# A change to a kernel

A Trainium2 kernel in raw Bass for eight cores. Each change is traced through the code before it is run; then its result is given, and at the end why.

## The inputs

From the reference program:

~~~python
kernel_name = 'mk_seq_postln_d1_jaxref_1024_2afbf0'
def setup_inputs(seed: int = 0):
    np.random.seed(seed)
    _w = jnp.asarray
    def _L0_attn_setup():
        import jax, jax.numpy as jnp
        import numpy as np
        EPS = 1e-06
        N_HEADS = 16
        def elu_feature_map(x):
            return jax.nn.elu(x) + 1.0
        key = jax.random.key(seed)
        ks = jax.random.split(key, 5)
        B, S, D = (4, 4096, 1024)
        scale = 1.0 / np.sqrt(D)
        x = jax.random.normal(ks[0], (B, S, D), dtype=jnp.float32)
        Wq = jax.random.normal(ks[1], (D, D), dtype=jnp.float32) * scale
        Wk = jax.random.normal(ks[2], (D, D), dtype=jnp.float32) * scale
        Wv = jax.random.normal(ks[3], (D, D), dtype=jnp.float32) * scale
        Wo = jax.random.normal(ks[4], (D, D), dtype=jnp.float32) * scale
        return {'x': x, 'Wq': Wq, 'Wk': Wk, 'Wv': Wv, 'Wo': Wo}
    _L0_attn_in = _L0_attn_setup()
    def _L0_ffn_setup():
        import jax, jax.numpy as jnp
        import numpy as np
        DIM = 1024
        HIDDEN = 3072
        SCALE = 1.0 / 127.0
        def _dequant(w_int, dtype):
            return w_int.astype(dtype) * jnp.asarray(SCALE, dtype)
        key = jax.random.key(seed)
        k_x, k_g, k_u, k_d = jax.random.split(key, 4)
        x = jax.random.normal(k_x, (4, 2048, DIM), dtype=jnp.float32)
        w_gate = jax.random.randint(k_g, (HIDDEN, DIM), -127, 128, dtype=jnp.int32)
        w_up = jax.random.randint(k_u, (HIDDEN, DIM), -127, 128, dtype=jnp.int32)
        w_down = jax.random.randint(k_d, (DIM, HIDDEN), -127, 128, dtype=jnp.int32)
        return {'x': x, 'w_gate': w_gate, 'w_up': w_up, 'w_down': w_down}
    _L0_ffn_in = _L0_ffn_setup()
    _d = {
        "L0_attn_x": _L0_attn_in["x"],
        "L0_attn_Wq": _L0_attn_in["Wq"],
        "L0_attn_Wk": _L0_attn_in["Wk"],
        "L0_attn_Wv": _L0_attn_in["Wv"],
        "L0_attn_Wo": _L0_attn_in["Wo"],
        "L0_ffn_w_gate": _L0_ffn_in["w_gate"],
        "L0_ffn_w_up": _L0_ffn_in["w_up"],
        "L0_ffn_w_down": _L0_ffn_in["w_down"],
    }
    _x0 = _d["L0_attn_x"]
    _d["L0_attn_x"] = jax.random.normal(jax.random.fold_in(jax.random.key(seed), 1), (16, 2048, 1024), dtype=_x0.dtype)
    del _x0
    return _d
~~~

## The kernel

This version passes the check below. Parts that the changes do not touch are left out, as marked.

~~~python
import contextlib
import numpy as np
import concourse.bass as bass
import concourse.mybir as mybir
from concourse.bass_utils import run_bass_kernel_spmd
F32 = mybir.dt.float32
BF16 = mybir.dt.bfloat16
I32 = mybir.dt.int32
AF = mybir.ActivationFunctionType
ALU = mybir.AluOpType
AXX = mybir.AxisListType.X
NCORES = 8
SEQ = 2048
NSEQ = 2
D = 1024
KT = 8
H = 16
HD = 64
FF = 3072
NM = 24
NPAIR = NM // 2
TOKENS = NSEQ * SEQ
NTILE = TOKENS // 512
NCH = TOKENS // 128
SCH = SEQ // 128
NPASS = 4
CPP = NCH // NPASS
UNITS = 2 * NPAIR
INV127 = 1.0 / 127.0
EPS_ATTN = 1e-6
EPS_LN = 1e-5
A11, A22, SUM_D, SUM_R, SUM_T, DIF_L, DIF_R = range(7)
class Signals:
    def __init__(self, nc, stack, counts):
        self.nc, self.stack, self.counts = nc, stack, counts
        self.sems, self.now, self.passed = {}, {}, {}
    def sem(self, name):
        if name not in self.sems:
            self.sems[name] = self.stack.enter_context(self.nc.semaphore(name))
            self.now[name] = 0
        return self.sems[name]
    def then_inc(self, inst, name, key, by=1):
        inst.then_inc(self.sem(name), by)
        self.now[name] += by
        self.counts[name, key] = self.now[name]
    def wait_all(self, eng, name):
        self.sem(name)
        if self.now[name]:
            self.wait_ge(eng, name, ("all", self.now[name]))
    def wait_ge(self, eng, name, key):
        value = key[1] if isinstance(key, tuple) and key[0] == "all" else self.counts.get((name, key), 1)
        covered = self.passed.setdefault(id(eng), {})
        if covered.get(name, 0) < value:
            covered[name] = value
            eng.wait_ge(self.sem(name), value)
def projection_ring():
# ... lines 57 to 60 left out
    for i in range(SCH):
        order += [("K", SCH + i), ("V", SCH + i)]
        if i == 0:
            order.append(("S", 0))
        order.append(("Q", i))
        if i in WO_A2:
            order.append(("W", (0, WO_A2[i])))
        if i in O_A2:
            order.append(("O", O_A2[i]))
    for i in range(SCH):
        order.append(("Q", SCH + i))
        if i == 0:
            order.append(("S", 1))
        if i in WO_A3:
            order.append(("W", (1, WO_A3[i])))
    return order
WO_A2 = {i: i - 4 for i in range(4, 12)}
WO_A3 = {i: i - 8 for i in range(8, 16)}
O_A2 = {13: 0, 15: 1}
O_A3 = {2: 2, 4: 3, 6: 4, 8: 5, 10: 6, 12: 7}
T_A3 = {11: 0, 13: 1, 15: 2}
EARLY_UNITS = list(range(4, UNITS)) + [0, 1, 2, 3]
UNITS_A1 = {c: EARLY_UNITS[c - 8] for c in range(8, SCH)}
UNITS_A2 = {i: EARLY_UNITS[8 + i] for i in range(SCH)}
RING = projection_ring()
RING_POS = {what: n for n, what in enumerate(RING)}
FREED = {"K": "k_feat", "V": "v_copied", "Q": "q_feat", "S": "ksum_bc", "W": "w_evicted", "O": "o_sum"}
STAGE = (("D", 0), ("O", 0), ("O", 1), ("D", 1), ("O", 2), ("D", 2), ("O", 3), ("D", 3),
         ("O", 4), ("D", 4), ("O", 5), ("T", 0), ("D", 5), ("O", 6), ("T", 1), ("O", 7),
         ("D", 6), ("T", 2), ("T", 3), ("D", 7))
PRODUCTS = (("m3", 0, A11, "diff"), ("m2", 1, SUM_R, "b11"), ("m1", 2, SUM_D, "sum_d"),
            ("m6", 3, DIF_L, "sum_t"), ("m5", 0, SUM_T, "b22"), ("m4", 1, A22, "dif_l"),
            ("m7", 2, DIF_R, "sum_r"))
def emit(counts):
    nc = bass.Bass("TRN2", target_bir_lowering=False,
                   detect_race_conditions=False, dynamic_dma_scratch_size=2048)
    x_hbm = nc.dram_tensor("x", [TOKENS, D], F32, kind="ExternalInput")
    xt_hbm = nc.dram_tensor("xt", [NTILE, 128, KT * 512], F32, kind="ExternalInput")
    w_hbm = {n: nc.dram_tensor(n + "_t", [KT, 128, D], F32, kind="ExternalInput")
             for n in ("wk", "wv", "wq", "wo")}
    gu_hbm = nc.dram_tensor("gu", [UNITS, 128, 2048], I32, kind="ExternalInput")
    wd_hbm = nc.dram_tensor("wdi", [NM // 4, 128, 4 * D], I32, kind="ExternalInput")
    out_hbm = nc.dram_tensor("out", [TOKENS, D], F32, kind="ExternalOutput")
    gus_hbm = nc.dram_tensor("gus", [UNITS, 128, 7 * 512], BF16)
    kvwo_hbm = nc.dram_tensor("kvwo", [NSEQ, KT, 128, D], BF16)
    q_hbm = nc.dram_tensor("qs", [NCH, 128, D], BF16)
    with contextlib.ExitStack() as ctx:
        E = ctx.enter_context
        S = Signals(nc, ctx, counts)
        @contextlib.contextmanager
        def overlay():
            with contextlib.ExitStack() as st:
                yield lambda *a: st.enter_context(nc.sbuf_tensor(*a))
        with overlay() as A:
            wk = A("wk", [128, KT, D], BF16)
            wv = A("wv", [128, KT, D], BF16)
            wo = A("wo", [128, KT, D], BF16)
# ... lines 118 to 123 left out
        h = E(nc.sbuf_tensor("h", [128, NM, 1024], BF16))
# ... lines 125 to 127 left out
        wd = E(nc.sbuf_tensor("wd", [128, NM, D], BF16))
        with overlay() as A:
            kvwo_r = A("kvwo_r", [128, 7, D], BF16)
        gu_ring = E(nc.sbuf_tensor("gu_ring", [128, 4, 7 * 512], BF16))
# ... lines 132 to 134 left out
        tsum = E(nc.sbuf_tensor("tsum", [128, 5, 4, 512], BF16))
# ... lines 136 to 138 left out
        ln1T = E(nc.sbuf_tensor("ln1T", [128, KT, 1024], BF16))
# ... lines 140 to 145 left out
        ln1_bf = E(nc.sbuf_tensor("ln1_bf", [128, 10, D], BF16))
        with overlay() as A:
            xT67 = A("xT67", [128, 2, KT, 512], BF16)
            x_f = A("x_f", [128, 2, D], F32)
            q_in = A("q_in", [128, 2, D], BF16)
        with overlay() as A:
            A("gap_p", [128, 2, D], BF16)
            dres = A("dres", [128, 2, D], F32)
        silu = E(nc.sbuf_tensor("silu", [128, 4, 512], BF16))
        tmp_u = E(nc.sbuf_tensor("tmp_u", [128, 6, 512], F32))
        tmp_g = E(nc.sbuf_tensor("tmp_g", [128, 6, 512], F32))
        with overlay() as A:
            kvwo_l = A("kvwo_l", [128, D], BF16)
        q_tm = E(nc.sbuf_tensor("q_tm", [128, 3, D], BF16))
        zq = E(nc.sbuf_tensor("zq", [128, H, HD + 1], F32))
        ksum = E(nc.sbuf_tensor("ksum", [128, D], BF16))
        ones = E(nc.sbuf_tensor("ones", [128, 128], F32))
        zr = E(nc.sbuf_tensor("zr", [128, 2, 2, H], F32))
        eps = E(nc.sbuf_tensor("eps", [128, 1], F32))
        stats = E(nc.sbuf_tensor("stats", [128, 8, 8], F32))
        ps0 = E(nc.psum_tensor("ps0", [128, 1024], F32))
        ps1 = E(nc.psum_tensor("ps1", [128, 1024], F32))
        ps2 = E(nc.psum_tensor("ps2", [128, 1024], F32))
        ps3 = E(nc.psum_tensor("ps3", [128, 1024], F32))
        xT = ([xT03[:, t, :, :] for t in range(4)] + [xT45[:, t, :, :] for t in range(2)]
              + [xT67[:, t, :, :] for t in range(2)])
        kvbd = (kvbd0, kvbd1)
# ... lines 173 to 183 left out
        def ring_bank(kind, key):
            if (kind, key) == ("K", 3):
                return ps0
            return (ps1, ps2, ps3)[RING_POS[kind, key] % 3]
        def k_slot(c):
            return k_early[:, c - 4, :] if 4 <= c < 8 else k_tm[:, c % 4, :]
        def o_bank(P, k):
            if P == 0:
                return ring_bank("O", k) if ("O", k) in RING_POS else ps0
            return (ps2, ps3)[k % 2]
        def q_slot(i):
            if i % 5 < 3:
                return q_tm[:, i % 5, :]
            return k_early[:, i % 5 - 1, :] if i < SCH else q_ext1[:, i % 5 - 3, :]
        def unit_blocks(u):
            return gu_ring[:, u % 4, :].rearrange("p (b c) -> p b c", b=7)
        def zq_slot(i):
            return zq_ext if i >= SCH and i % 2 else zq
        def d_bank(k):
            return (ps1, ps0)[k % 2]
        def kvwo_of(P, pair):
            if P == 0:
                return wo[:, pair, :]
            return kvwo_r[:, pair, :] if pair < 7 else kvwo_l[:]
        def ln1_of(P, k):
            return ln1_bf[:, (P * CPP + k) % 10, :]
        def tensor_program(t):
            def ring_free(kind, key):
                n = RING_POS[kind, key]
                if n >= 3:
                    was, of = RING[n - 3]
                    S.wait_ge(t, FREED[was], (0, of) if was == "O" else of)
            def head():
                for j in range(KT):
                    S.wait_ge(t, f"x0_ld{j}", 0)
                    S.wait_ge(t, f"wk_ld{j}", 0)
                    for c in range(4):
                        for hl in range(2):
                            mm = t.matmul(ring_bank("K", c)[:, hl * 512:(hl + 1) * 512],
                                          xT[0][:, j, c * 128:(c + 1) * 128],
                                          wk[:, j, hl * 512:(hl + 1) * 512],
                                          start=(j == 0), stop=(j == KT - 1))
                        if j == KT - 1:
                            S.then_inc(mm, "k_proj", c)
            def project(kind, c, w, done):
                tile, tok = c // 4, (c % 4) * 128
                if tile == 1:
                    S.wait_ge(t, f"x1_ld{tok // 256}", 0)
                elif tile > 1:
                    S.wait_ge(t, f"xT{tile}_ld", 0)
                if kind == "Q":
                    S.wait_ge(t, "wq_ld", 0)
                ring_free(kind, c)
                bank = ring_bank(kind, c)
                for j in range(KT):
                    if kind == "V" and c == 0:
                        S.wait_ge(t, f"wv_ld{j}", 0)
                    for hl in range(2):
                        mm = t.matmul(bank[:, hl * 512:(hl + 1) * 512],
                                      xT[tile][:, j, tok:tok + 128],
                                      w[:, j, hl * 512:(hl + 1) * 512],
                                      start=(j == 0), stop=(j == KT - 1))
# ... lines 246 to 260 left out
            def kv_wo(s, p):
                ring_free("W", (s, p))
                S.wait_ge(t, "kvbd_made", s)
                S.wait_ge(t, "wo_ld" if s == 0 else f"wo_b_ld{p}", 0)
                for hl in range(2):
                    mm = t.matmul(ring_bank("W", (s, p))[:, hl * 512:(hl + 1) * 512],
                                  kvbd[s][:, p, :], wos[s][:, p, hl * 512:(hl + 1) * 512],
                                  start=True, stop=True)
                S.then_inc(mm, "w_prod", (s, p))
            def k_sum(s):
                ring_free("S", s)
                S.wait_ge(t, "ones_set", 0)
                S.wait_ge(t, "k_summed", s * SCH + SCH - 1)
                for hl in range(2):
                    mm = t.matmul(ring_bank("S", s)[:, hl * 512:(hl + 1) * 512], ones[:],
                                  ksum_acc[:, hl * 512:(hl + 1) * 512], start=True, stop=True)
                S.then_inc(mm, "s_prod", s)
            def o_proj(P, k):
                if P > 0:
                    S.wait_ge(t, "kvwo_ld", P)
                S.wait_ge(t, f"q_ld{k % 2}", (P, k))
                if P == 0:
                    S.wait_ge(t, "w_evicted", (0, 7))
                    if ("O", k) in RING_POS:
                        ring_free("O", k)
                    else:
                        S.wait_ge(t, "kvbd_made", 1)
                        S.wait_ge(t, "o_sum", (0, k - 1))
                elif k >= 2:
                    S.wait_ge(t, "o_sum", (P, k - 2))
                elif k == 0:
                    S.wait_ge(t, "silu21", (P - 1, NPAIR - 1))
                    S.wait_ge(t, "h21", (P - 1, NPAIR - 1))
                else:
                    S.wait_ge(t, "c11", (P - 1, NPAIR - 1, 1))
                bank = o_bank(P, k)
                for p in range(KT):
                    w = kvwo_of(P, p)
                    for hl in range(2):
                        mm = t.matmul(bank[:, hl * 512:(hl + 1) * 512],
                                      q_in[:, k % 2, p * 128:(p + 1) * 128],
                                      w[:, hl * 512:(hl + 1) * 512],
                                      start=(p == 0), stop=(p == KT - 1))
                S.then_inc(mm, "o_proj", (P, k))
            def bank_ready(P, pair, m, mat):
                if pair > 0:
                    prev = (P, pair - 1)
                    if m == "m3":
                        S.wait_ge(t, "c12", prev + (mat,))
                        S.wait_ge(t, "silu12" if mat == 0 else "h12", prev)
                    elif m == "m2":
                        S.wait_ge(t, "e1", prev + (mat,))
                        S.wait_ge(t, "silu21" if mat == 0 else "h21", prev)
                    elif m == "m1":
                        S.wait_ge(t, "c11", prev + (mat,))
                    elif m == "m6":
                        S.wait_ge(t, "c22", prev + (mat,))
                elif P == 0:
# ... lines 319 to 321 left out
                    elif m == "m6":
                        S.wait_ge(t, "o_sum", (0, 7))
                else:
                    if m == "m3":
                        S.wait_ge(t, "d_sum", (P - 1, 6))
# ... lines 327 to 332 left out
            def gate_up(P, pair):
# ... lines 334 to 336 left out
                for m, b, block, operand in PRODUCTS:
                    for mat in range(2):
                        slot = pair % 2 * 2 + mat
                        u = 2 * pair + mat
                        if P == 0 and pair < 2:
                            S.wait_ge(t, f"unit_sum{slot}", u)
                        else:
                            S.wait_ge(t, f"gu_ld{slot}", (P, pair))
                        if m in ("m3", "m2", "m1", "m6"):
# ... lines 346 to 399 left out
            for i in range(SCH):
# ... lines 401 to 405 left out
                if i in WO_A2:
                    kv_wo(0, WO_A2[i])
                if i in O_A2:
                    o_proj(0, O_A2[i])
                kv_product(SCH + i - 1)
            for i in range(SCH):
# ... lines 412 to 415 left out
                if i in WO_A3:
                    kv_wo(1, WO_A3[i])
                if i in O_A3:
                    o_proj(0, O_A3[i])
            for P in range(NPASS):
                for pair in range(NPAIR):
                    gate_up(P, pair)
                for what, k in STAGE:
                    if what == "D":
                        down(P, k)
                    elif what == "O" and P + 1 < NPASS:
                        o_proj(P + 1, k)
        def query_norm(eng, i):
            S.wait_ge(eng, "z_inv", i)
            q3 = q_slot(i).rearrange("p (h e) -> p h e", h=H)
            zi = zr[:, i % 2, 1, :]
            S.then_inc(eng.tensor_tensor(q3, q3, zi.unsqueeze(2).broadcast_to([128, H, HD]),
                                         ALU.mult), "q_norm", i)
        def vector_program(v):
            def key_feature(c):
                S.wait_ge(v, "k_exp", c)
                S.then_inc(v.scalar_tensor_tensor(k_slot(c), ring_bank("K", c)[:], 0.0,
                                                  k_slot(c), ALU.max, ALU.add),
                           "k_feat", c)
            def query_feature(i):
                S.wait_ge(v, "q_exp", i)
                S.then_inc(v.scalar_tensor_tensor(q_slot(i), ring_bank("Q", i)[:], 0.0,
                                                  q_slot(i), ALU.max, ALU.add),
                           "q_feat", i)
            def query_inverse(i):
                zs, zi = zr[:, i % 2, 0, :], zr[:, i % 2, 1, :]
                S.wait_ge(v, "zq", i)
                if i >= 2:
                    S.wait_ge(v, "q_norm", i - 2)
                S.then_inc(v.tensor_reduce(zs, zq_slot(i)[:], AXX, ALU.add), "z_sum", i)
                S.wait_ge(v, "z_sum", i)
                S.then_inc(v.reciprocal(zi, zs), "z_inv", i)
            def make_kvbd(s):
                if s == 1:
                    S.wait_ge(v, "v_proj", NCH - 1)
                S.then_inc(v.memset(kvbd[s][:], 0.0), "kvbd_zero", s)
                S.wait_ge(v, "kvbd_zero", s)
                S.wait_ge(v, "kv_prod", s * SCH + SCH - 1)
                acc = ps0[:].rearrange("p (c d) -> p c d", c=KT)
                v.tensor_copy(kvbd[s][0:64, :, 0:64], acc[0:64, :, 0:64])
                S.then_inc(v.tensor_copy(kvbd[s][64:128, :, 64:128], acc[64:128, :, 64:128]),
                           "kvbd_made", s)
            def unit_sums(u):
                b = unit_blocks(u)
                S.wait_ge(v, f"unit_ld{u % 4}", u)
                S.wait_ge(v, f"unit_half{u % 4}", u)
                v.tensor_tensor(b[:, SUM_D:SUM_R + 1, :], b[:, A11:DIF_L + 1:DIF_L, :],
                                b[:, A22:A22 + 1, :].broadcast_to([128, 2, 512]), ALU.add)
                S.then_inc(v.tensor_tensor(b[:, SUM_T, :], b[:, A11, :], b[:, DIF_R, :],
                                           ALU.add), "unit_part", u)
                S.wait_ge(v, "unit_part", u)
                S.then_inc(v.tensor_tensor(b[:, DIF_L:DIF_R + 1, :], b[:, DIF_L:DIF_R + 1, :],
                                           b[:, A11:A22 + 1, :], ALU.subtract),
                           f"unit_sum{u % 4}", u)
            def moments(what, key, slot, first):
                st = stats[:, slot, :]
                if first:
                    S.then_inc(v.tensor_scalar(st[:, 2:3], st[:, 0:1], -1.0 / D, None, ALU.mult),
                               f"{what}_nm", key)
                    S.wait_ge(v, f"{what}_nm", key)
                    S.then_inc(v.tensor_tensor(st[:, 3:4], st[:, 2:3], st[:, 2:3], ALU.mult),
                               f"{what}_msq", key)
                    return
                S.wait_ge(v, f"{what}_msq", key)
                S.wait_ge(v, f"{what}_sq", key)
                S.then_inc(v.scalar_tensor_tensor(st[:, 4:5], st[:, 1:2], 1.0 / D, st[:, 3:4],
                                                  ALU.mult, ALU.subtract), f"{what}_var", key)
            def o_residual(P, k):
                S.wait_ge(v, "o_proj", (P, k))
                S.wait_ge(v, f"x_ld{k % 2}", (P, k))
                S.then_inc(v.scalar_tensor_tensor(x_f[:, k % 2, :], o_bank(P, k)[:], 1.0,
                                                  x_f[:, k % 2, :], ALU.mult, ALU.add,
                                                  accum_out=stats[:, k % 4, 0:1]),
                           "o_sum", (P, k))
                S.wait_ge(v, "o_sum", (P, k))
                moments("o", (P, k), k % 4, True)
            def d_residual(P, k):
                S.wait_ge(v, "d_proj", (P, k))
                if k >= 2:
                    S.wait_ge(v, f"out{k % 2}", (P, k - 2))
                else:
                    S.wait_ge(v, "h11", (P, NPAIR - 1))
                    S.wait_ge(v, "fsum", (P, NPAIR - 1, 1))
                S.then_inc(v.scalar_tensor_tensor(dres[:, k % 2, :], d_bank(k)[:],
                                                  INV127 * INV127, ln1_of(P, k),
# ... lines 506 to 510 left out
                moments("d", (P, k), 4 + k % 4, False)
            def token_sums(P, k):
                lo, hi = slice(k * 128, (k + 1) * 128), slice((k + 4) * 128, (k + 5) * 128)
                b11, b12 = ln1T[:, 0:4, lo], ln1T[:, 0:4, hi]
                b21, b22 = ln1T[:, 4:8, lo], ln1T[:, 4:8, hi]
                S.wait_ge(v, f"ln1T{k % 2}", (P, k))
                S.wait_ge(v, f"ln1T{k % 2}", (P, k + 4))
                if P > 0:
                    S.wait_ge(v, "m7", (P - 1, NPAIR - 1, 1))
                elif k == 0:
                    S.wait_ge(v, "q_proj", 23)
                    S.wait_ge(v, "qT1", 13)
                    S.wait_ge(v, "qT0", 14)
                v.tensor_tensor(tsum[:, 0, :, lo], b11, b22, ALU.add)
                v.tensor_tensor(tsum[:, 1, :, lo], b12, b22, ALU.subtract)
                v.tensor_tensor(tsum[:, 2, :, lo], b21, b11, ALU.subtract)
                v.tensor_tensor(tsum[:, 3, :, lo], b11, b12, ALU.add)
                S.then_inc(v.tensor_tensor(tsum[:, 4, :, lo], b21, b22, ALU.add),
                           "t_sum", (P, k))
            def ff_diff(P, pair, mat):
                w = tmp[mat]
                S.wait_ge(v, "c3", (P, pair, mat))
                S.wait_ge(v, "m2", (P, pair, mat))
                if pair > 0:
                    S.wait_ge(v, "fsum", (P, pair - 1, mat))
                S.then_inc(v.tensor_tensor(w[:, DIFF, :], w[:, C3, :], bank_b[mat],
                                           ALU.subtract), "diff", (P, pair, mat))
            def ff_ysum(P, pair, mat):
                w = tmp[mat]
                S.wait_ge(v, "m1", (P, pair, mat))
                S.wait_ge(v, "diff", (P, pair, mat))
                if pair > 0:
                    S.wait_ge(v, "silu22" if mat == 0 else "h22", (P, pair - 1))
                S.then_inc(v.tensor_tensor(w[:, Y, :], bank_c[mat], w[:, DIFF, :], ALU.add),
                           "ysum", (P, pair, mat))
            def ff_c22(P, pair, mat):
                w = tmp[mat]
                S.wait_ge(v, "m6", (P, pair, mat))
                S.wait_ge(v, "ysum", (P, pair, mat))
                S.then_inc(v.tensor_tensor(w[:, Y, :], bank_e[mat], w[:, Y, :], ALU.add),
                           "c22", (P, pair, mat))
            def ff_e1(P, pair, mat):
                w = tmp[mat]
                S.wait_ge(v, "m4", (P, pair, mat))
                S.wait_ge(v, "c12", (P, pair, mat))
                if pair > 0:
                    S.wait_ge(v, "silu11" if mat == 0 else "h11", (P, pair - 1))
                elif P > 0 and mat == 1:
                    S.wait_ge(v, "out1", (P - 1, 7))
                S.then_inc(v.tensor_tensor(w[:, F, :], bank_b[mat], w[:, C12, :],
                                           ALU.subtract), "e1", (P, pair, mat))
            def ff_c11(P, pair, mat):
                w = tmp[mat]
                S.wait_ge(v, "m7", (P, pair, mat))
                S.wait_ge(v, "fsum", (P, pair, mat))
                S.then_inc(v.tensor_tensor(w[:, F, :], bank_c[mat], w[:, F, :], ALU.add),
                           "c11", (P, pair, mat))
            def ff_h12(P, pair):
                S.wait_ge(v, "silu12", (P, pair))
                S.wait_ge(v, "c12", (P, pair, 1))
                if pair == 0:
                    if P > 0:
                        S.wait_ge(v, "d_proj", (P - 1, 7))
                    else:
                        S.wait_ge(v, "o_proj", (0, 7))
                        S.wait_ge(v, "w_prod", (1, 7))
                        S.wait_ge(v, "kvwo_st0", (1, 6))
# ... lines 578 to 583 left out
            def ff_h21(P, pair):
                S.wait_ge(v, "silu21", (P, pair))
                S.then_inc(v.tensor_tensor(h[:, 2 * pair + 1, 0:512], bank_b[1], silu[:, 1, :],
                                           ALU.mult), "h21", (P, pair))
# ... lines 588 to 594 left out
            for i in range(SCH):
# ... lines 596 to 602 left out
                if i > 0:
                    query_inverse(i - 1)
                    query_norm(v, i - 1)
                if i in O_A2:
                    o_residual(0, O_A2[i])
                    moments("o", (0, O_A2[i]), O_A2[i] % 4, False)
            for i in range(SCH):
                query_feature(SCH + i - 1)
                if i == 0:
                    S.wait_ge(v, "v_proj", NCH - 1)
                    S.then_inc(v.memset(zq_ext[:, :, HD:HD + 1], EPS_ATTN), "zq_set", 1)
                if i == 1:
                    make_kvbd(1)
                k = O_A3.get(i - 1)
                if k is not None:
                    o_residual(0, k)
                if i > 0:
                    query_inverse(SCH + i - 2)
                if i == 1:
                    query_norm(v, SCH - 1)
                if k is not None:
                    moments("o", (0, k), k % 4, False)
                if i in T_A3:
                    token_sums(0, T_A3[i])
            query_feature(NCH - 1)
            token_sums(0, 3)
            query_inverse(NCH - 2)
            query_inverse(NCH - 1)
            for P in range(NPASS):
                for pair in range(NPAIR):
                    ff_diff(P, pair, 0)
                    ff_diff(P, pair, 1)
                    ff_ysum(P, pair, 0)
                    ff_ysum(P, pair, 1)
                    ff_c22(P, pair, 0)
                    ff_c22(P, pair, 1)
                    ff_e1(P, pair, 0)
                    ff_h12(P, pair)
                    ff_e1(P, pair, 1)
                    ff_h21(P, pair)
                    ff_c11(P, pair, 0)
                    ff_c11(P, pair, 1)
                for what, k in STAGE:
# ... lines 646 to 650 left out
                    elif what == "T" and P + 1 < NPASS:
                        token_sums(P + 1, k)
        def scalar_program(a):
            def key_exp(c):
# ... lines 655 to 666 left out
            def value_copy(c):
                S.wait_ge(a, "v_proj", c)
                if c >= 4:
                    S.wait_ge(a, "kv_prod", c - 4)
                S.then_inc(a.activation(v_tm[:, c % 4, :], ring_bank("V", c)[:], AF.Copy),
                           "v_copied", c)
            def query_exp(i):
# ... lines 674 to 678 left out
                elif i == 3:
                    S.wait_ge(a, "k_summed", 7)
                neg = neg0 if i < SCH else neg1
                if i > SCH:
                    S.wait_ge(a, "q_exp", i - 1)
# ... lines 684 to 689 left out
            def ksum_copy(s):
                S.wait_ge(a, "s_prod", s)
                if s == 1:
                    S.wait_ge(a, "zq", SCH - 1)
                S.then_inc(a.activation(ksum[:], ring_bank("S", s)[:], AF.Copy), "ksum_bc", s)
            def kvwo_evict(s, p):
                S.wait_ge(a, "w_prod", (s, p))
                S.then_inc(a.activation(wos[s][:, p, :], ring_bank("W", (s, p))[:], AF.Copy),
                           "w_evicted", (s, p))
            def inv_std(what, key, st):
                S.wait_ge(a, f"{what}_var", key)
                S.wait_ge(a, "eps_set", 0)
                S.then_inc(a.activation(st[:, 5:6], st[:, 4:5], AF.Ln, bias=eps[:]),
                           f"{what}_log", key)
                S.wait_ge(a, f"{what}_log", key)
                S.then_inc(a.activation(st[:, 6:7], st[:, 5:6], AF.Exp, scale=-0.5),
                           f"{what}_rstd", key)
                S.wait_ge(a, f"{what}_rstd", key)
                S.then_inc(a.activation(st[:, 7:8], st[:, 2:3], AF.Copy, scale=st[:, 6:7]),
                           f"{what}_shift", key)
                S.wait_ge(a, f"{what}_shift", key)
            def o_square(P, k):
                st = stats[:, k % 4, :]
                S.wait_ge(a, "o_sum", (P, k))
                n = P * CPP + k
                if n == 0:
                    S.wait_ge(a, "w_prod", (0, 7))
                elif n == 6:
                    S.wait_ge(a, "s_prod", 1)
                if n >= 10:
                    S.wait_ge(a, f"ln1T{(n - 10) % 2}", ((n - 10) // CPP, (n - 10) % CPP))
                    S.wait_ge(a, "d_normed", ((n - 10) // CPP, (n - 10) % CPP))
                S.then_inc(a.activation(ln1_of(P, k), x_f[:, k % 2, :], AF.Square,
                                        accum_out=st[:, 1:2]), "o_sq", (P, k))
            def o_norm(P, k):
                st = stats[:, k % 4, :]
                inv_std("o", (P, k), st)
                S.then_inc(a.activation(ln1_of(P, k), x_f[:, k % 2, :], AF.Identity,
                                        scale=st[:, 6:7], bias=st[:, 7:8]), "o_normed", (P, k))
            def d_norm(P, k):
                st = stats[:, 4 + k % 4, :]
                S.wait_ge(a, "d_sum", (P, k))
                S.then_inc(a.activation(ln1_of(P, k), dres[:, k % 2, :], AF.Square,
                                        accum_out=st[:, 1:2]), "d_sq", (P, k))
                inv_std("d", (P, k), st)
                S.then_inc(a.activation(dres[:, k % 2, :], dres[:, k % 2, :], AF.Identity,
                                        scale=st[:, 6:7], bias=st[:, 7:8]), "d_normed", (P, k))
                S.wait_ge(a, "d_normed", (P, k))
                tok = (P * CPP + k) * 128
                S.wait_all(a, f"out{k % 2}")
                S.then_inc(a.dma_start(out_hbm[tok:tok + 128, :], dres[:, k % 2, :]),
                           f"out{k % 2}", (P, k), 16)
            def ff_c3(P, pair, mat):
                S.wait_ge(a, "m3", (P, pair, mat))
                if pair > 0:
                    S.wait_ge(a, "diff", (P, pair - 1, mat))
                elif P == 0:
                    S.wait_ge(a, "o_normed", (0, 7))
                    S.wait_ge(a, "q_proj", NCH - 1)
                elif mat == 0:
                    S.wait_ge(a, "o_normed", (P, 7))
                else:
                    S.wait_ge(a, "out0", (P - 1, 6))
                S.then_inc(a.activation(tmp[mat][:, C3, :], bank_a[mat], AF.Copy),
                           "c3", (P, pair, mat))
            def ff_c12(P, pair, mat):
                S.wait_ge(a, "m5", (P, pair, mat))
                if pair > 0:
                    S.wait_ge(a, "e1", (P, pair - 1, mat))
                S.then_inc(a.activation(tmp[mat][:, C12, :], bank_a[mat], AF.Copy),
                           "c12", (P, pair, mat))
            def ff_silu12(P, pair):
                if pair > 0:
                    S.wait_ge(a, "h12", (P, pair - 1))
                S.then_inc(a.activation(silu[:, 0, :], bank_a[0], AF.Silu, scale=INV127),
                           "silu12", (P, pair))
            def ff_silu21(P, pair):
                S.wait_ge(a, "e1", (P, pair, 0))
                if pair > 0:
                    S.wait_ge(a, "h21", (P, pair - 1))
                S.then_inc(a.activation(silu[:, 1, :], bank_b[0], AF.Silu, scale=INV127),
                           "silu21", (P, pair))
            def ff_silu22(P, pair):
                S.wait_ge(a, "c22", (P, pair, 0))
                if pair > 0:
                    S.wait_ge(a, "h22", (P, pair - 1))
                S.then_inc(a.activation(silu[:, 2, :], tmp_g[:, Y, :], AF.Silu, scale=INV127),
                           "silu22", (P, pair))
            def ff_silu11(P, pair):
                S.wait_ge(a, "c11", (P, pair, 0))
                if pair > 0:
                    S.wait_ge(a, "h11", (P, pair - 1))
                S.then_inc(a.activation(silu[:, 3, :], tmp_g[:, F, :], AF.Silu, scale=INV127),
                           "silu11", (P, pair))
            S.wait_ge(a, "eps_set", 0)
            a.activation(stats[:, 0, 0:1], eps[:], AF.Exp)
# ... lines 786 to 792 left out
            for i in range(SCH):
# ... lines 794 to 798 left out
                if i in WO_A2:
                    kvwo_evict(0, WO_A2[i])
                if i in O_A2:
                    o_square(0, O_A2[i])
                    o_norm(0, O_A2[i])
            for i in range(SCH):
                query_exp(SCH + i)
                if i == 0:
                    ksum_copy(1)
                k = O_A3.get(i - 1)
                if k is not None:
                    o_square(0, k)
# ... lines 811 to 832 left out
        def gpsimd_program(p):
            def slab(dst, src, name):
                S.wait_all(p, name)
                S.then_inc(p.dma_start(dst, src), name, 0, 16)
            def x_tile(n):
                slab(xT[n].rearrange("p a b -> p (a b)"), xt_hbm[n], f"xT{n}_ld")
            def matrix(dst, name):
                slab(dst[:], w_hbm[name][:].rearrange("j p d -> p j d"), f"{name}_ld")
            def unit_load(u, before):
                if before is not None:
                    S.wait_ge(p, f"unit_st{u % 4}", before)
                    S.wait_ge(p, f"unit_sum{u % 4}", before)
                b = unit_blocks(u)
                S.wait_all(p, f"unit_half{u % 4}")
                S.then_inc(p.dma_start(b[:, DIF_L:DIF_R + 1, :].rearrange("p a b -> p (a b)"),
                                       gu_hbm[u, :, 0:1024]), f"unit_half{u % 4}", u, 16)
                S.wait_all(p, f"unit_ld{u % 4}")
                S.then_inc(p.dma_start(b[:, A11:A22 + 1, :].rearrange("p a b -> p (a b)"),
                                       gu_hbm[u, :, 1024:2048]), f"unit_ld{u % 4}", u, 16)
            def down_load(g):
                if g < 4:
                    S.wait_ge(p, "q_proj", SCH - 1)
                else:
                    S.wait_ge(p, "q_proj", NCH - 1)
                slab(wd[:, 4 * g:4 * g + 4, :].rearrange("p a b -> p (a b)"), wd_hbm[g],
                     f"wd_ld{g}")
            def key_sum(c):
                S.wait_ge(p, "k_feat", c)
                if c % SCH == 0:
                    if c > 0:
                        S.wait_ge(p, "s_prod", 0)
                    S.then_inc(p.tensor_copy(ksum_acc[:], k_slot(c)), "k_summed", c)
                else:
                    S.wait_ge(p, "k_summed", c - 1)
                    S.then_inc(p.tensor_tensor(ksum_acc[:], ksum_acc[:], k_slot(c),
                                               ALU.add), "k_summed", c)
            def query_z(i):
# ... lines 870 to 875 left out
                if i >= SCH:
                    S.wait_ge(p, "v_proj", NCH - 1)
                S.wait_ge(p, "zq_set", 1 if i > SCH else 0)
                S.then_inc(p.tensor_tensor(zq_slot(i)[:, :, 0:HD],
                                           q_slot(i).rearrange("p (h e) -> p h e", h=H),
                                           ksum[:].rearrange("p (h e) -> p h e", h=H),
                                           ALU.mult), "zq", i)
            def ff_h22(P, pair):
                S.wait_ge(p, "silu22", (P, pair))
                S.wait_ge(p, "c22", (P, pair, 1))
                S.wait_ge(p, "h12", (P, 0))
                S.then_inc(p.tensor_tensor(h[:, 2 * pair + 1, 512:1024], tmp_u[:, Y, :],
                                           silu[:, 2, :], ALU.mult), "h22", (P, pair))
            def ff_fsum(P, pair, mat):
                w = tmp[mat]
                S.wait_ge(p, "e1", (P, pair, mat))
                S.wait_ge(p, "diff", (P, pair, mat))
                S.then_inc(p.tensor_tensor(w[:, F, :], w[:, F, :], w[:, DIFF, :], ALU.add),
                           "fsum", (P, pair, mat))
            def ff_h11(P, pair):
                S.wait_ge(p, "silu11", (P, pair))
                S.wait_ge(p, "c11", (P, pair, 1))
                S.then_inc(p.tensor_tensor(h[:, 2 * pair, 0:512], tmp_u[:, F, :], silu[:, 3, :],
                                           ALU.mult), "h11", (P, pair))
            for j in range(KT):
                slab(xT[0][:, j, :], xt_hbm[0, :, j * 512:(j + 1) * 512], f"x0_ld{j}")
                slab(wk[:, j, :], w_hbm["wk"][j], f"wk_ld{j}")
            for n in range(2):
                slab(xT[1][:, :, n * 256:(n + 1) * 256],
                     xt_hbm[1].rearrange("p (a b) -> p a b", a=KT)[:, :, n * 256:(n + 1) * 256],
                     f"x1_ld{n}")
            for j in range(KT):
                slab(wv[:, j, :], w_hbm["wv"][j], f"wv_ld{j}")
            x_tile(2)
            for c in range(SCH):
                if c == 6:
                    x_tile(3)
                elif c == 8:
                    matrix(wq, "wq")
                elif c == 11:
                    x_tile(4)
                elif c == 14:
# ... lines 918 to 921 left out
                elif c >= 9:
                    n = c - 5
                    unit_load(EARLY_UNITS[n], EARLY_UNITS[n - 4] if n >= 4 else None)
            for i in range(SCH):
                if i == 0:
# ... lines 927 to 937 left out
            for i in range(SCH):
                if i - 1 in range(KT):
                    S.wait_ge(p, "k_proj", NCH - 1)
                    slab(wo_b[:, i - 1, :], w_hbm["wo"][i - 1], f"wo_b_ld{i - 1}")
                query_z(SCH + i - 1)
                if i > 1:
# ... lines 944 to 957 left out
        def sync_program(y):
            def unit_store(u):
                S.wait_ge(y, f"unit_sum{u % 4}", u)
                S.wait_all(y, f"unit_st{u % 4}")
                S.then_inc(y.dma_start(gus_hbm[u], gu_ring[:, u % 4, :]), f"unit_st{u % 4}",
                           u, 16)
            def query_turn(i):
                S.wait_ge(y, "q_norm", i)
                if i >= 2:
                    S.wait_ge(y, f"q_st{i % 2}", i - 2)
                S.wait_all(y, f"qT{i % 2}")
                S.then_inc(y.dma_start(qT[:, i % 2, :, :], q_slot(i), transpose=True),
                           f"qT{i % 2}", i, 16)
            def query_store(i):
                S.wait_ge(y, f"qT{i % 2}", i)
                S.wait_all(y, f"q_st{i % 2}")
                S.then_inc(y.dma_start(q_hbm[i], qT[:, i % 2, :, :].rearrange(
                    "p a b -> p (a b)")), f"q_st{i % 2}", i, 16)
            def kvwo_store(s, p):
                S.wait_ge(y, "w_evicted", (s, p))
                S.wait_all(y, f"kvwo_st{p % 2}")
                S.then_inc(y.dma_start(kvwo_hbm[s, p], wos[s][:, p, :]),
                           f"kvwo_st{p % 2}", (s, p), 16)
            def kvwo_load(P):
                s = P * CPP // SCH
                S.wait_ge(y, "kvwo_st0", (s, 6))
                S.wait_ge(y, "kvwo_st1", (s, 7))
                S.wait_all(y, "kvwo_ld")
                S.wait_ge(y, "m7", (P - 1, NPAIR - 2, 1))
                if P == 1:
                    S.wait_ge(y, f"qT{(NCH - 1) % 2}", NCH - 1)
                    S.wait_ge(y, f"qT{(NCH - 2) % 2}", NCH - 2)
                S.wait_ge(y, "o_proj", (P - 1, 7))
                S.wait_all(y, "kvwo_l_ld")
                S.then_inc(y.dma_start(kvwo_l[:], kvwo_hbm[s, 7]), "kvwo_l_ld", P, 16)
                S.wait_ge(y, "kvwo_l_ld", P)
                S.then_inc(y.dma_start(kvwo_r[:], kvwo_hbm[s, 0:7].rearrange(
                    "j p d -> p j d")), "kvwo_ld", P, 16)
            def o_loads(P, k):
                n = P * CPP + k
                if k >= 2:
                    S.wait_ge(y, "o_normed", (P, k - 2))
                    S.wait_ge(y, "o_proj", (P, k - 2))
                elif P > 0:
                    S.wait_ge(y, "fsum", (P - 1, NPAIR - 1, 0))
                    S.wait_ge(y, "silu11", (P - 1, NPAIR - 1))
                    S.wait_ge(y, "silu22", (P - 1, NPAIR - 1))
                S.wait_all(y, f"x_ld{k % 2}")
                S.then_inc(y.dma_start(x_f[:, k % 2, :], x_hbm[n * 128:(n + 1) * 128, :]),
                           f"x_ld{k % 2}", (P, k), 16)
                S.wait_ge(y, f"q_st{n % 2}", n)
                S.wait_all(y, f"q_ld{k % 2}")
                S.then_inc(y.dma_start(q_in[:, k % 2, :], q_hbm[n]), f"q_ld{k % 2}", (P, k), 16)
            def ln1_turn(P, k):
                S.wait_ge(y, "o_normed", (P, k))
                if P > 0:
                    S.wait_ge(y, "m7", (P - 1, NPAIR - 1, 1))
                elif k == 0:
                    S.wait_ge(y, "kv_prod", NCH - 1)
                    S.wait_ge(y, "k_summed", NCH - 1)
                S.wait_all(y, f"ln1T{k % 2}")
                S.then_inc(y.dma_start(ln1T[:, :, k * 128:(k + 1) * 128], ln1_of(P, k),
                                       transpose=True), f"ln1T{k % 2}", (P, k), 16)
            def gu_load(P, pair):
                for mat in range(2):
                    slot = pair % 2 * 2 + mat
                    u = 2 * pair + mat
                    if pair >= 2:
                        S.wait_ge(y, "m7", (P, pair - 2, mat))
                    elif pair == 0:
                        S.wait_ge(y, "o_proj", (P, 7))
                    else:
                        S.wait_ge(y, "m7", (P - 1, NPAIR - 1, mat))
                    S.wait_ge(y, f"unit_st{u % 4}", u)
                    if P == 0 and pair < 4:
                        S.wait_ge(y, f"unit_st{u % 4}", u - 4)
                    S.wait_all(y, f"gu_ld{slot}")
                    S.then_inc(y.dma_start(gu_ring[:, slot, :], gus_hbm[u]), f"gu_ld{slot}",
                               (P, pair), 16)
            for c in UNITS_A1:
                unit_store(UNITS_A1[c])
            for i in range(SCH):
                if i >= 2:
                    query_turn(i - 2)
                if i >= 3:
                    query_store(i - 3)
                if i in UNITS_A2:
                    unit_store(UNITS_A2[i])
                if i - 1 in WO_A2:
                    kvwo_store(0, WO_A2[i - 1])
                if i in (10, 11):
                    o_loads(0, i - 10)
                if i - 1 in O_A2:
                    o_loads(0, O_A2[i - 1] + 2)
            for i in range(SCH):
                query_turn(SCH + i - 2)
                query_store(SCH + i - 3)
                if i == 0:
                    o_loads(0, 3)
                if i == 2:
                    ln1_turn(0, 0)
                    ln1_turn(0, 1)
                if i - 1 in WO_A3:
                    kvwo_store(1, WO_A3[i - 1])
                k = O_A3.get(i - 2)
                if k is not None:
                    if k + 2 < CPP:
                        o_loads(0, k + 2)
                    ln1_turn(0, k)
            kvwo_store(1, WO_A3[SCH - 1])
            query_turn(NCH - 2)
            query_store(NCH - 3)
            query_turn(NCH - 1)
            query_store(NCH - 2)
            query_store(NCH - 1)
            for P in range(NPASS):
                for pair in range(2, NPAIR):
                    gu_load(P, pair)
                if P + 1 < NPASS:
                    kvwo_load(P + 1)
                    gu_load(P + 1, 1)
                    o_loads(P + 1, 0)
                    o_loads(P + 1, 1)
                    for k in range(CPP):
                        ln1_turn(P + 1, k)
                        if k + 2 < CPP:
                            o_loads(P + 1, k + 2)
                    gu_load(P + 1, 0)
            S.wait_ge(y, "out0", (NPASS - 1, 6))
            S.wait_ge(y, "out1", (NPASS - 1, 7))
        with nc.Block() as block:
            block.sync(sync_program)
            block.tensor(tensor_program)
            block.vector(vector_program)
            block.scalar(scalar_program)
            block.gpsimd(gpsimd_program)
    return nc
def build_program():
    counts = {}
    emit(counts)
    return emit(counts)
def _gu_units(wg, wu):
    both = np.stack([wg, wu]).reshape(2, NPAIR, 2, 128, 2, 4, 128)
    blocks = [both[:, :, r, :, c] for r, c in ((1, 0), (0, 1), (0, 0), (1, 1))]
    img = np.stack(blocks)
    return np.ascontiguousarray(img.transpose(2, 1, 5, 0, 4, 3)).reshape(UNITS, 128, 2048)
def kernel(L0_attn_x, L0_attn_Wq, L0_attn_Wk, L0_attn_Wv, L0_attn_Wo,
           L0_ffn_w_gate, L0_ffn_w_up, L0_ffn_w_down):
    X = np.ascontiguousarray(np.asarray(L0_attn_x))
    wd = np.asarray(L0_ffn_w_down)
    imgs = {n + "_t": np.ascontiguousarray(np.asarray(w).T).reshape(KT, 128, D)
            for n, w in (("wq", L0_attn_Wq), ("wk", L0_attn_Wk),
                         ("wv", L0_attn_Wv), ("wo", L0_attn_Wo))}
    imgs["gu"] = _gu_units(np.asarray(L0_ffn_w_gate), np.asarray(L0_ffn_w_up))
# ... lines 1112 to 1125 left out
    for c in range(NCORES):
        out[NSEQ * c:NSEQ * (c + 1)] = np.asarray(
            resu.results[c]["out"]).reshape(NSEQ, SEQ, D)
    return out
~~~

## The check

Each version is built for the chip and then run in the instruction-level simulator with its race detector on. The run must end, and the outputs must be finite and agree with the reference within bounds. A version can fail by a data race, a semaphore race, a deadlock, NaN or inf, wrong values, a read of memory that it has not written, or a refusal by the build. The simulator fills memory that was never written with NaN and refuses most reads of bytes that still belong to an earlier tile.

## Change 1, to the kernel above

~~~diff
--- before.py
+++ after.py
@@ -76,9 +76,9 @@
     return order
 WO_A2 = {i: i - 4 for i in range(4, 12)}
 WO_A3 = {i: i - 8 for i in range(8, 16)}
-O_A2 = {13: 0, 15: 1}
-O_A3 = {2: 2, 4: 3, 6: 4, 8: 5, 10: 6, 12: 7}
-T_A3 = {11: 0, 13: 1, 15: 2}
+O_A2 = {}
+O_A3 = {2 * k: k for k in range(CPP)}
+T_A3 = {12: 0, 13: 1, 14: 2, 15: 3}
 EARLY_UNITS = list(range(4, UNITS)) + [0, 1, 2, 3]
 UNITS_A1 = {c: EARLY_UNITS[c - 8] for c in range(8, SCH)}
 UNITS_A2 = {i: EARLY_UNITS[8 + i] for i in range(SCH)}
@@ -625,7 +625,6 @@
                 if i in T_A3:
                     token_sums(0, T_A3[i])
             query_feature(NCH - 1)
-            token_sums(0, 3)
             query_inverse(NCH - 2)
             query_inverse(NCH - 1)
             for P in range(NPASS):
@@ -1045,18 +1044,13 @@
                     unit_store(UNITS_A2[i])
                 if i - 1 in WO_A2:
                     kvwo_store(0, WO_A2[i - 1])
-                if i in (10, 11):
-                    o_loads(0, i - 10)
+                if i in (14, 15):
+                    o_loads(0, i - 14)
                 if i - 1 in O_A2:
                     o_loads(0, O_A2[i - 1] + 2)
             for i in range(SCH):
                 query_turn(SCH + i - 2)
                 query_store(SCH + i - 3)
-                if i == 0:
-                    o_loads(0, 3)
-                if i == 2:
-                    ln1_turn(0, 0)
-                    ln1_turn(0, 1)
                 if i - 1 in WO_A3:
                     kvwo_store(1, WO_A3[i - 1])
                 k = O_A3.get(i - 2)
@@ -1070,6 +1064,7 @@
             query_turn(NCH - 1)
             query_store(NCH - 2)
             query_store(NCH - 1)
+            ln1_turn(0, CPP - 1)
             for P in range(NPASS):
                 for pair in range(2, NPAIR):
                     gu_load(P, pair)
~~~

### Trace

1. The diff in order.
 - Hunk 1 empties `O_A2`, makes `O_A3 = {0:0, 2:1, 4:2, 6:3, 8:4, 10:5, 12:6, 14:7}` and makes `T_A3 = {12:0, 13:1, 14:2, 15:3}`. It touches `RING`, `RING_POS`, `o_bank`, and the o-projection calls on four engines.
 - Hunk 2 drops the vector call `token_sums(0, 3)` after the loop; it now runs at i = 15.
 - Hunk 3 moves `o_loads(0, 0)` and `o_loads(0, 1)` to i = 14, 15 of the first sync loop (`x_f`, `q_in`, `x_ld*`, `q_ld*`), and drops `o_loads(0, 3)`, `ln1_turn(0, 0)` and `ln1_turn(0, 1)` from the second.
 - Hunk 4 adds `ln1_turn(0, CPP - 1)` after the last `query_store` (`ln1T`, `ln1T1`).

2. Ring. `projection_ring` appends `("O", ...)` in the printed part only under `if i in O_A2:`. With an empty `O_A2`, no such entry is added. The opening lines are left out, but the O entries that the schedule needs come from that branch. Positions after the old O entries shift, and so does `RING_POS % 3`. Every user calls `ring_bank`, and `ring_free` names `RING[n - 3]`, so the bank and its freeing wait shift together. Nothing fails there.

3. Banks of the moved projections. `o_bank(0, k)` returns `ring_bank("O", k) if ("O", k) in RING_POS else ps0`, so all eight k now use `ps0`. Does this hit the second sequence's kv accumulation, read as `acc = ps0[:]...` in `make_kvbd`? `o_proj` takes the else branch and waits `S.wait_ge(t, "kvbd_made", 1)`, which is incremented by the second copy out of `ps0`. The first copy is earlier on the same VectorE FIFO. The wait protects the accumulator.

4. Is `kvbd_made` for s = 1 reachable before the first `o_proj`? TensorE calls `o_proj(0, 0)` at i = 0 of the second loop. The vector program reaches `make_kvbd(1)` at i = 1, after `query_feature(SCH)`, which needs `q_exp` 16. RING puts Q 16 at the start of that loop, but the printed body of the tensor loop is partly left out. Order Q(16), S(1), then o_proj would let this wait be met; nothing more is claimed about the unseen lines.

5. The else branch has another wait: `S.wait_ge(t, "o_sum", (0, k - 1))`. Before the change, what was the smallest k here? k = 0 and 1 were in the ring, so the smallest was k = 2, with key (0, 1). Now k = 0 arrives, with key (0, -1).
 - `wait_ge` computes `value = key[1] if isinstance(key, tuple) and key[0] == "all" else self.counts.get((name, key), 1)`. The key's first element is 0, not "all", so the lookup is `counts.get(("o_sum", (0, -1)), 1)`.
 - Does any `then_inc` record that key? The printed one is in `o_residual`, with `"o_sum", (P, k)`, and k comes from `O_A2`, `O_A3` or `STAGE`, values 0 to 7. No key (0, -1) arises, in the first emit or the second. The default 1 stands.
 - Is the wait suppressed by `covered`? That needs TensorE to have already emitted a wait of at least 1 on `o_sum`. Such a wait, placed before the first o-projection, would block in the same way.
 So the tensor queue holds `o_sum >= 1` ahead of the matmuls of `o_proj(0, 0)`.

6. Who raises `o_sum` from 0? On the vector side the first `o_residual` is at i = 1 (`k = O_A3.get(i - 1)` gives 0). It begins `S.wait_ge(v, "o_proj", (P, k))` with (0, 0). That count is 1, and it is made only by `S.then_inc(mm, "o_proj", (P, k))`, behind the wait of step 5. The chain is closed: TensorE waits for `o_sum` 1, VectorE waits for `o_proj` 1, and each increment is behind the other's wait. VectorE is a strict FIFO. On TensorE the semaphore wait stands ahead of the matmuls in program order; the Trainium skill allows only LDWEIGHTS to be pulled ahead, with matmuls in order. No schedule frees it.

7. Loads for k = 0, 1. `o_loads(0, 0)` at i = 14 waits `q_st0` for chunk 0, and that store was issued at i = 3. `o_loads(0, 1)` at i = 15 waits for chunk 1, issued at i = 4. Both are earlier on the sync queue, and `o_proj` waits `q_ld{k % 2}`. For k = 2, the load at i = 2 of the second loop waits `o_normed` and `o_proj` of k = 0. These lines order the buffers correctly.

8. `token_sums(0, 3)` at vector i = 15 waits `S.wait_ge(v, f"ln1T{k % 2}", (P, k + 4))`, that is `ln1T1` for (0, 7). Odd k = 1, 3, 5, 7 give 16, 32, 48, 64, so the value is 64. Where is `ln1_turn(0, 7)` now? `O_A3.get(i - 2)` reaches 14 only at i = 16, outside the loop, so it is the added call after `query_store(NCH - 1)`.

9. What precedes that added call on sync? `query_turn(NCH - 1)` waits `q_norm` for chunk 31. `query_norm` waits `z_inv` for the same chunk, produced by `query_inverse(NCH - 1)` on VectorE. That call stands after the second loop, hence after `token_sums(0, 3)` at i = 15. VectorE would wait for `ln1T1` = 64, and sync would wait for `q_norm` 31 that depends on VectorE passing. Which engine runs `query_norm(31)` is in left-out lines, yet its wait on `z_inv` 31 holds for any. This is a second cycle, independent of the first. In the earlier kernel `ln1_turn(0, 7)` was issued at i = 14 of the sync loop, before `query_turn(NCH - 1)`.

10. Remaining places. `token_sums(0, 0)` at i = 12 needs `ln1_turn(0, 4)`, at sync i = 10, behind `query_turn(24)`. The vector program does `query_inverse(24)` at i = 10, so that is reachable. `token_sums(0, 1)` at i = 13 needs `ln1_turn(0, 5)` at sync i = 12, behind `query_turn(26)`; `query_inverse(26)` is at vector i = 12. `token_sums(0, 2)` at i = 14 needs (0, 6) at sync i = 14, behind `query_turn(28)`; `query_inverse(28)` is at vector i = 14, before the sums. These would proceed.

11. Weighing. Two cycles follow from printed waits. The first met is at `o_proj(0, 0)`, certain on every schedule: the default count 1 for key (0, -1) makes TensorE wait on its own consumer. The second, at `token_sums(0, 3)`, would stop the kernel even without the first. The parts before the stall show no new unordered access in the printed lines. The forecast is that the run stops with TensorE waiting on `o_sum` and VectorE on `o_proj`.

Verdict before the run: it deadlocks (chance of passing: 2 in 100).

### Result

The version deadlocked.

~~~text
DeadlockException: Deadlock detected!
simulate(): machine quiescent with 5 timeline(s) still parked — deadlock:
  Core 0: DVE waits for PE, PE waits for DVE.
  Core 0: DVE is stuck at I-9026 (EventSemaphore, just before kernel.py:491): o_proj (Sem121) is 0 and must be >= 1. PE I-2582 (Matmult, kernel.py:300) would add 1, but comes 16 instructions after I-2566, where PE is stuck; 31 more instructions would add to it.
  Core 0: PE is stuck at I-2566 (EventSemaphore, just before kernel.py:300): o_sum (Sem183) is 0 and must be >= 1. DVE I-9028 (TensorScalarPtr, kernel.py:491) would add 1, but comes 2 instructions after I-9026, where DVE is stuck; 31 more instructions would add to it.
  Core 0: PL is stuck at I-14304 (EventSemaphore, just before kernel.py:878): z_sum (Sem235) is 15 and must be >= 16. DVE I-9035 (TensorReduce, kernel.py:450) would add 1, but comes 9 instructions after I-9026, where DVE is stuck; 16 more instructions would add to it.
  Core 0: ACT is stuck at I-12098 (EventSemaphore, just before kernel.py:685): q_proj (Sem174) is 17 and must be >= 18. PE I-2599 (Matmult, kernel.py:242) would add 1, but comes 33 instructions after I-2566, where PE is stuck; 14 more instructions would add to it.
  Core 0: SP is stuck at I-211 (EventSemaphore, just before kernel.py:968): q_norm (Sem108) is 15 and must be >= 16. PL I-14312 (TensorTensor, kernel.py:432) would add 1, but comes 8 instructions after I-14304, where PL is stuck; 16 more instructions would add to it.
~~~

## Trying a fix

Steps 5 and 6 found it: `o_sum` is 0 and must be >= 1 at PE I-2566, while DVE I-9026 waits for `o_proj`. Chunk 0 needs no `o_sum` wait. Step 9's second cycle is mended by moving `ln1_turn(0, CPP - 1)` ahead, keeping `T_A3`.

~~~diff
--- before.py
+++ after.py
@@ -286,5 +286,6 @@
                     else:
                         S.wait_ge(t, "kvbd_made", 1)
-                        S.wait_ge(t, "o_sum", (0, k - 1))
+                        if k > 0:
+                            S.wait_ge(t, "o_sum", (0, k - 1))
                 elif k >= 2:
                     S.wait_ge(t, "o_sum", (P, k - 2))
@@ -1059,4 +1060,5 @@
                         o_loads(0, k + 2)
                     ln1_turn(0, k)
+            ln1_turn(0, CPP - 1)
             kvwo_store(1, WO_A3[SCH - 1])
             query_turn(NCH - 2)
@@ -1065,5 +1067,4 @@
             query_store(NCH - 2)
             query_store(NCH - 1)
-            ln1_turn(0, CPP - 1)
             for P in range(NPASS):
                 for pair in range(2, NPAIR):
~~~

`kvbd_made` still guards `ps0` for chunk 0, and `o_sum` guards it for the others. `ln1_turn(0, 7)` then waits only for `o_normed` of chunk 7, which needs vector work ahead of `token_sums(0, 3)`; `ln1T1` still reaches 64. The main risk is left-out first-pass bank waits: `RING` lost two entries, so its last entries use other banks. Left-out scalar waits are a smaller risk. A pass is likely. Chance of passing: 80 in 100.

The patched version passed the check.

The run confirms that the two edits together end the deadlock with correct values; it was a simulator run, not a chip run. No run tested the `ln1_turn` move alone. The forecast's "waits only for `o_normed`" is false: `S.wait_all(y, f"ln1T{k % 2}")` also waits for the earlier odd-chunk turns. The new tables stay; only hunk 4's placement goes. The bank risk was a guess at left-out lines.

## Why change 1 failed

The rule comes from the code: `wait_ge` uses `self.counts.get((name, key), 1)`, so a key that nothing records becomes a wait for 1.

The `o_proj` line also stands in the kernel before the change. There k = 0 and 1 are in `RING_POS` and take `ring_free`, so the smallest k reaching the line is 2, with recorded key (0, 1). A chip would hang too: the Trainium skill's page "Debugging Trainium Hangs" lists unsatisfiable semaphore waits as a cause.

The trace in hindsight. The forecast of a deadlock was right. Steps 5 and 6 decided it.

Step 9 is false in "sync would wait for `q_norm` 31". `query_turn(NCH - 2)` comes first, and `query_inverse(NCH - 2)` also follows `token_sums(0, 3)`, so sync would park at chunk 30. The second cycle still holds in the code of the failing version; no run reached it.

The result settles step 4's doubt: PE is parked at `o_sum`, so it has passed `kvbd_made`. Steps 2 and 4 rested partly on left-out lines.

In the patched version sync issues `ln1_turn(0, 7)` after its second loop but before `query_turn(NCH - 2)`, so the turn that `token_sums(0, 3)` needs no longer stands behind chunks 30 and 31.

To carry over. When a table change sends a smaller index into a branch that waits on the index minus one, check that the key for the smallest index is recorded, and what the lookup's default makes the engine wait for.
